# A change to a kernel

A Trainium2 kernel in raw Bass. Each change is traced through the code before it is run; then its result is given, and at the end why.

## The inputs

From the reference program:

~~~python
kernel_name = 'mk_flamingo_gated_d4_seqx_r4_8a89f1'
~~~

The reference program's inputs, by name, type and shape:

~~~text
x: float32 [8, 256, 256]
ctx_768: float32 [8, 256, 192]
mask_BxS_bk0: bool [8, 256]
g_xattn: float32 [4]
g_ffn: float32 [4]
L0_xattn_Wv: float32 [128, 256]
L0_xattn_bv: float32 [128]
L0_xattn_Wt: float32 [128, 192]
L0_xattn_bt: float32 [128]
L0_ffn_router_w: float32 [8, 256]
L0_ffn_router_b: float32 [8]
L0_ffn_w1: float32 [8, 256, 1024]
L0_ffn_b1: float32 [8, 1024]
L0_ffn_w2: float32 [8, 1024, 256]
L0_ffn_b2: float32 [8, 256]
L0_ffn_gamma: float32 [256]
L0_ffn_beta: float32 [256]
L1_xattn_Wq: float32 [256, 256]
L1_xattn_Wkv: float32 [512, 192]
L1_ffn_Wg: float32 [8, 256]
L1_ffn_W1: float32 [8, 682, 256]
L1_ffn_W2: float32 [8, 682, 256]
L1_ffn_W3: float32 [8, 256, 682]
L2_xattn_w_q: float32 [256, 1024]
L2_xattn_w_k: float32 [192, 1024]
L2_xattn_w_v: float32 [192, 1024]
L2_xattn_w_o: float32 [1024, 256]
L2_xattn_b_o: float32 [256]
L2_ffn_gate_w: float32 [8, 256]
L2_ffn_gate_bias: float32 [8]
L2_ffn_w1: float32 [8, 256, 256]
L2_ffn_w3: float32 [8, 256, 256]
L2_ffn_w2: float32 [8, 256, 256]
L2_ffn_sw1: float32 [512, 256]
L2_ffn_sw3: float32 [512, 256]
L2_ffn_sw2: float32 [256, 512]
L3_xattn_Wq: float32 [256, 256]
L3_xattn_bq: float32 [256]
L3_xattn_Wk: float32 [192, 256]
L3_xattn_bk: float32 [256]
L3_xattn_Wv: float32 [192, 256]
L3_xattn_bv: float32 [256]
L3_xattn_Wo: float32 [256, 256]
L3_xattn_bo: float32 [256]
L3_ffn_g_info: float32 [12, 2, 256]
L3_ffn_W_qkv: float32 [256, 768]
L3_ffn_W_proj: float32 [256, 256]
L3_ffn_b_proj: float32 [256]
~~~

## The kernel

This version passes the check below. Parts that the changes do not touch are left out, as marked.

~~~python
import math
from collections import defaultdict
from contextlib import ExitStack
import concourse.bass as bass
from concourse import mybir
F32 = mybir.dt.float32
U8 = mybir.dt.uint8
I32 = mybir.dt.int32
F32R = mybir.dt.float32r
ALU = mybir.AluOpType
ACT = mybir.ActivationFunctionType
AXX = mybir.AxisListType.X
RMAX = bass.bass_isa.ReduceOp.max
P = 128
B, S, D = 8, 256, 256
T = S // P
NT = B * T
DC = D // P
# ... lines 19 to 23 left out
ROWS = 256
NBLK = NT * P // ROWS
# ... lines 26 to 28 left out
BLOCKS = 8 * XROWS // ROWS + 16
F1T = -(-F1 // P)
F2 = 256
NE = 8
# ... lines 33 to 43 left out
class Attn:
    def __init__(self, name, d, qscale):
# ... lines 46 to 52 left out
        self.jobs = [j % 7 for j in range(12)]
        self.fills = self.groups // 2
class Packed:
    def __init__(self, name, qscale, mask=False, bias=False, clip=False, proj=False, own=False):
# ... lines 57 to 73 left out
        self.total = {"ct": 16 * B * ctx, "cs": 2 * B * ctx, "xs": 2 * B, "ws": 6, "qs": 2 * B, "ks": 2 * B,
# ... lines 75 to 82 left out
L1X = Packed("l1x", 0.25, mask=True)
L2X = Attn("l2x", 64, 0.125)
L3X = Packed("l3x", 0.25, bias=True, clip=True, proj=True)
L3F = Packed("l3f", 0.25, proj=True, own=True)
class Mix:
    def __init__(self, name, f, ring, cuts, slots, shared):
        self.name, self.f, self.ring, self.cuts, self.slots, self.shared = name, f, ring, cuts, slots, shared
        self.ft = -(-f // P)
        self.up = expert_size(f) - self.ft * D
        self.parts = len(cuts)
        self.first = NBLK if shared else 0
        self.jobs = [tuple(range(shared))] * self.first + [(shared + k,) for k in range(NE + DYN)]
        self.sets = shared + NE + DYN
        self.tiles = [[(w, h) for w in job for h in range(self.ft)] for job in self.jobs]
        self.a0 = [sum(len(t) for t in self.tiles[:k]) for k in range(len(self.jobs) + 1)]
# ... lines 98 to 105 stand in the diff
        for q in range(4):
            self.total[f"gt{q}"] = 16 * 2 * NT // 4
        for q in range(4):
            self.total[f"xg{q}"] = 16 * len(range(q, NE + DYN, 4))
            self.total[f"ys{q}"] = 16 * len(range(q, NE + DYN, 4))
        for q in range(ring):
            for part in range(self.parts):
                self.total[f"w{q + ring * part}"] = 16 * len(range(q, self.sets, ring))
            self.total[f"wd{q}"] = 16 * len(range(q, self.sets, ring))
    def columns(self, part):
        return slice(0 if part == 0 else self.cuts[part - 1], self.cuts[part])
    def part_of(self, h):
        return next(k for k, c in enumerate(self.cuts) if min((h + 1) * 2 * DC * P, self.up) <= c)
    def loaded(self, w, part):
        q = f"w{w % self.ring + self.ring * part}"
        return q, self.base[q] + 16 * (w // self.ring + 1)
    def down_loaded(self, w):
        q = f"wd{w % self.ring}"
        return q, self.base[q] + 16 * (w // self.ring + 1)
# ... lines 125 to 158 left out
def build(nc, a, out, layers=8):
    ctx = ExitStack()
    with ctx:
# ... lines 162 to 168 left out
        bank = [ctx.enter_context(nc.psum_tensor(f"bank{k}", [P, 512], F32)) for k in range(8)]
# ... lines 170 to 193 left out
        EW = expert_size(F1)
# ... lines 195 to 221 left out
        def halves_of(hi, lo):
            parts = [t.rearrange("p (w c f) -> p w c f", w=3, c=DC) for t in (hi, lo)]
            return [[t[:, w, :, :] for t in parts] for w in range(3)]
# ... lines 225 to 227 left out
        ew = under("ew", [P, 2, EW])
        ewl = sb("ewl", [P, 2, EW], F32R)
        w2 = under("w2", [P, 2, EW])
        ewh = sb("ewh", [P, 2, EW], F32R)
        n2q, n2k = DC * L2X.groups * P, L2X.kt * L2X.groups * P
        n2v, n2o = L2X.kt * L2X.width, L2X.width // P * D
        wq["l2x"] = w2[:, 0, 0:n2q].rearrange("p (c f) -> p c f", c=DC)
        wk["l2x"] = w2[0:L2X.kdim, 0, n2q:n2q + n2k].rearrange("p (c f) -> p c f", c=L2X.kt)
        wv["l2x"] = w2[0:L2X.kdim, 1, 0:n2v].rearrange("p (c f) -> p c f", c=L2X.kt)
        wo["l2x"] = w2[:, 1, n2v:n2v + n2o].rearrange("p (c f) -> p c f", c=L2X.width // P)
        w01 = ew[:, 0, 0:DC * F0 // 2 * 2].rearrange("p (c f) -> p c f", c=DC)
        w02 = ew[:, 1, 0:F0 // P * D].rearrange("p (c f) -> p c f", c=F0 // P)
        def set_of(e, s, w):
            flat = e[:, :, :].rearrange("p u w -> p (u w)")
            o = w % s.ring * expert_size(s.f)
            return flat[:, o:o + expert_size(s.f)]
        def weights(e, s, w, part):
            return set_of(e, s, w)[:, s.columns(part)]
# ... lines 246 to 253 stand in the diff
        arena = under("arena", [P, ARENA])
        split = sb("split", [P, ARENA], F32R)
        xn = sb("xn", [P, T, D])
        xt = sb("xt", [P, DC, S])
        ct = sb("ct", [CK, 2, S])
        bst = sb("bst", [P, T, 6]); mv = sb("mv", [P, T, 2]); rstd = sb("rstd", [P, T])
        o = [0]
        def cut(n):
            o[0] += n
            return arena[:, o[0] - n:o[0]]
        q8 = cut(8 * S).rearrange("p (g s) -> p g s", g=8)
        qT = q8
        kT = cut(8 * S).rearrange("p (g s) -> p g s", g=8)
        v = cut(T * NH * 64).rearrange("p (t n) -> p t n", t=T)
        prob = [cut(512) for _ in range(3)]
        probT = [cut(512) for _ in range(8)]
        oTs = cut(8 * S).rearrange("p (g s) -> p g s", g=8)
        on = [sb(f"on{t}", [P, D]) for t in range(T)]
        xt2 = arena[:, ARENA - DC * S:ARENA].rearrange("p (c s) -> p c s", c=DC)
        xtb = [xt, xt2]
        guided = 1200
        sq = [arena[:, guided + k * 512:guided + (k + 1) * 512] for k in range(2)]
        gprod = arena[:, guided + 1024:guided + 1536]
        ssq, ssg, inv, inv2 = (arena[:, guided + 2048 + k * NT * NH:guided + 2048 + (k + 1) * NT * NH] for k in range(4))
        hid0 = arena[:, 0:F0 // P * S].rearrange("p (c s) -> p c s", s=S)
        class Room:
            pass
        rooms = {}
        for s in (L1F, L2F):
            r = rooms[s.name] = Room()
            o[0] = 0
# ... lines 285 to 292 stand in the diff
            assert o[0] <= ARENA, (o[0], ARENA)
            r.back = arena[:, 0:2 * NT * D].rearrange("p (t d) -> p t d", d=D)
        assert o[0] <= ARENA, (o[0], ARENA)
        scr = sb("scr", [P, NT * NE * NE])
        sil = [sb(f"sil{k}", [P, ROWS]) for k in range(4)]
        tmp = scr[:, 0:D]
        z = scr[:, D:2 * D]
        nmax = sb("nmax", [P, NH + 1, T])
        esum = sb("esum", [P, NH, T])
        rec = sb("rec", [P, NH])
        recs = sb("recs", [P, T, NH])
        idle = sb("idle", [P, 3])
        pidle = sb("pidle", [P, 1])
        norms = sb("norms", [P, 2 * T])
        diag = probT[0][:, 0:T * P].rearrange("p (t q) -> p t q", t=T)
# ... lines 308 to 321 left out
        tri = sb("tri", [P, NE, NE])
        sim = sb("sim", [P, NT]); regm = sb("regm", [P, NT]); ss = sb("ss", [P, 4 * NH])
        qk4 = sb("qk4", [P, NT, 4])
        qp, kp = qk4[:, :, 0:2], qk4[:, :, 2:4]
        mrow = sb("mrow", [P, 2, S])
        bm = sb("bm", [P, NH]); rsel = sb("rsel", [P, P]); wcol = sb("wcol", [P, 1])
        def xnb(b, t):
            return xn[:, t, :] if b == 0 else on[t][:, :]
        names = ("x_in", "w0_in", "w0f_in", "att_in", "consts", "tanh", "phase", "out_done", "w3_in", "w2a_in", "w2b_in",
                 "xn", "xnT", "xt", "rq", "rd", "zero")
        g = {n: sem(n) for n in names}
        def group(p, *ns):
            return {n: sem(f"{p}_{n}") for n in ns}
        ph = {"l2x": group("l2x", "ct", "q", "k", "v", "qc", "kc", "vc", "s", "mx", "e", "pT", "pTc", "pv", "oc", "dve",
                           "y", "yr", "pn", "psum")}
# ... lines 337 to 344 stand in the diff
        for s in (L1X, L3X, L3F):
            ph[s.name] = pk
        for s, then in ((L1X, L3X), (L3X, L3F)):
            then.base.update((n, s.base[n] + s.total[n]) for n in s.total)
        table = nc.dram_tensor("rows_by_expert", (BLOCKS, ROWS, D), F32, kind="Internal").ap()
        block = ctx.enter_context(nc.Block())
        n_phase = {"l0x": 1, "l0f": 2, "l1x": 3, "l1f": 4, "l2x": 5, "l2f": 6, "l3x": 7, "sim": 8, "l3f": 9}
        order = [["l0x"], ["l0f"], ["l1x"], ["l1f"], ["l2x"], ["l2f"], ["l3x"], ["sim", "l3f"]]
        run = [n for l in order[:layers] for n in l]
        attn = {s.name: s for s in (L2X,)}
        packs = {s.name: s for s in (L1X, L3X, L3F)}
        asked, requests = {}, 0
        for n, one in (("l0x", 1 + B), ("l0f", 1 + B), ("l1x", B), ("l1f", 1), ("l2x", B), ("l2f", 1), ("l3x", B),
                       ("sim", 2)):
            asked[n] = requests
# ... lines 360 to 365 left out
        def entered(name, n):
            return n + (n_phase[name] - 1) * B
        @block.sync
        def _(sp):
# ... lines 370 to 382 left out
            def load_set(s, w, src, free_up=None, free_down=None):
# ... lines 384 to 394 left out
                for part in range(s.parts):
                    sp.dma_start(weights(ew, s, w, part), src[:, s.columns(part)]).then_inc(mo[s.loaded(w, part)[0]], 16)
                if free_down:
                    sp.wait_ge(mo["y"], free_down)
                sp.dma_start(set_of(ew, s, w)[:, s.up:], src[:, s.up:]).then_inc(mo[s.down_loaded(w)[0]], 16)
            def first_experts(s, src):
                sp.wait_ge(g["phase"], n_phase[s.name] - 1 - (1 if s.shared else 0))
                for w in range(s.ring):
                    load_set(s, w, src)
            def experts(s, src):
                m, r, at = mo, rooms[s.name], s.base
                def block(k):
                    e = k - s.first
                    if e < NE:
                        return slice(e * (XROWS // ROWS), e * (XROWS // ROWS) + 1)
                    return bass.ds(sp.value_load(dyni[0:1, 1, e - NE:e - NE + 1], min_val=0, max_val=BLOCKS - 1), 1)
                def rows_for(k):
# ... lines 412 to 416 left out
                    if e >= 4:
                        sp.wait_ge(m["tp"], at["tp"] + k - 3)
# ... lines 419 to 423 left out
                for k, job in enumerate(s.jobs):
                    e = k - s.first
                    if s.first <= k + 3 < len(s.jobs):
                        rows_for(k + 3)
                    if e >= -1:
                        for w in job:
                            if w + s.ring < s.sets:
                                load_set(s, w + s.ring, src, at["a"] + s.a0[k + 1], at["y"] + k + 1)
                    if e >= 0:
                        to = block(k)
                        sp.wait_ge(m["yo"], at["yo"] + k + 1)
                        sp.dma_start(table[to, :, :].rearrange("o (t p) d -> p (o t) d", p=P), r.y[e % 4])\
                            .then_inc(m[f"ys{e % 4}"], 16)
            def packing(s):
# ... lines 438 to 448 left out
                def rows_of(pack, hl, j, parts, done):
                    for slot, part in enumerate(parts):
                        r0 = 64 * j + 16 * slot
                        sp.dma_start(pack[r0:r0 + 16, :, :].bitcast(F32), hl[:, part, j, :].bitcast(F32)).then_inc(done, 16)
# ... lines 453 to 508 left out
        def _(pool):
# ... lines 510 to 539 left out
            for e in range(NE):
                for row, value in enumerate((e * XROWS, e * (XROWS // ROWS) + 1)):
                    nc.gpsimd.memset(ebase[:, row, e:e + 1], float(value)).then_inc(g["consts"], 1)
                    done[0] += 1
            for e in range(16):
                for row, value in enumerate((e, NE * XROWS // ROWS + e, e * ROWS)):
# ... lines 546 to 573 left out
            def split_packed(s):
                at = s.base["ws"]
                for w, r in enumerate((P, s.kdim, s.kdim)):
                    high = w16[s.name][w][0]
                    nc.gpsimd.tensor_copy(high[0:r, :, :], raw[s.name][0:r, w, :, :]).then_inc(pk["ws"], 1)
                pool.wait_ge(pk["ws"], at + 3)
                for w, r in enumerate((P, s.kdim, s.kdim)):
                    high, low = w16[s.name][w]
                    nc.gpsimd.tensor_tensor(low[0:r, :, :], raw[s.name][0:r, w, :, :], high[0:r, :, :], ALU.subtract)\
                        .then_inc(pk["ws"], 1)
            def packing(s):
# ... lines 585 to 598 left out
                def parts(dst, src, done, k):
                    nc.gpsimd.tensor_copy(dst[:, 0, :, :], src).then_inc(m[done], 1)
                    pool.wait_ge(m[done], at[done] + 2 * k + 1)
                    nc.gpsimd.tensor_tensor(dst[:, 1, :, :], src, dst[:, 0, :, :], ALU.subtract).then_inc(m[done], 1)
# ... lines 603 to 608 left out
                def context(n):
# ... lines 610 to 612 left out
                    parts(cT16, ct[:, :, :], "cs", n)
                def with_bias(n):
                    pool.wait_ge(g["xn"], entered(s.name, n) * T + T)
# ... lines 616 to 630 left out
                for n in range(-3, B + 1):
# ... lines 632 to 634 left out
                    for h in range(NH):
                        if s.clip and 0 <= n < B and by_pool(h + 1) > by_pool(h):
                            clamp(n, h)
                        if h == 4 and ahead:
                            filled("xT", n + 3)
                            parts(xT16, xt[:, :, :], "xs", n + 3)
                        if h == 9 and ahead:
                            filled("q", n + 3)
                            if n + 3 > 0:
                                pool.wait_ge(m["pq"], at["pq"] + s.loads * (n + 3))
                            parts(qhl, qf[:, :, :], "qs", n + 3)
                        if h == 10 and n + 4 < B and not s.own:
                            root({"asked": asked[s.name]}, n + 5, rstd[:, :], rstd[:, :], mhalf[:, 0:T])
                        if h == 12 and ahead:
                            filled("k", n + 3)
                            if n + 3 > 0:
                                pool.wait_ge(m["pk"], at["pk"] + s.loads * (n + 3))
                            parts(khl, kf[:, :, :], "ks", n + 3)
                        if h == 13 and s.proj and n + 4 < B:
# ... lines 654 to 674 stand in the diff
                    for w in range(2):
# ... lines 676 to 683 stand in the diff
                    split_packed(L3F)
                if not s.shared:
                    for sem_, jobs, pairs in (("w2b_in", 22, later2[2:4]), ("w2a_in", 23, later2[0:2])):
                        pool.wait_ge(m["a"], at["a"] + s.a0[jobs])
                        for dst, src in pairs:
                            pool.dma_start(dst, src).then_inc(g[sem_], 16)
                for q in range(4):
                    pool.wait_ge(m[f"ys{q}"], at[f"ys{q}"] + s.total[f"ys{q}"])
                for t in range(NT):
                    for w in range(2):
                        nc.gpsimd.indirect_dma_start(
                            r.back[:, 2 * t + w, :], None, all_rows,
                            bass.IndirectOffsetOnAxis(ap=sli[:, w, t:t + 1], axis=0)).then_inc(m[f"gt{t // 4}"], 16)
                if not s.shared:
                    for dst, src in later:
# ... lines 699 to 738 left out
        def _(dve):
# ... lines 740 to 767 left out
            def normalise(n, b):
                for t in range(T):
                    r = bass.ds(n * T + t, 1)
                    ts(xnb(b, t), x[:, n * T + t, :], mva[:, r, 0], rstda[:, r],
                       ALU.subtract, ALU.mult).then_inc(g["xn"], 1)
# ... lines 773 to 802 left out
            def feed_forward():
# ... lines 804 to 806 left out
                def step(n, b, first, last):
# ... lines 808 to 817 left out
                    for t in range(T):
                        ch.link(ts(zs[t], zs[t], mv[:, t, 0:1], rstd[:, t:t + 1], ALU.subtract, ALU.mult))
# ... lines 820 to 824 left out
            def attention(s, gi):
# ... lines 826 to 836 left out
                def front(n):
                    dve.wait_ge(g["rd"], m["asked"] + n + 1)
                    dve.wait_ge(g["xnT"], entries(s.name, n))
                    for t in range(T):
                        ts(xn[:, t, :], x[:, n * T + t, :], mv[:, t, 0:1], rstd[:, t:t + 1],
                           ALU.subtract, ALU.mult).then_inc(g["xn"], 1)
                def projected(n):
                    for j in range(s.qjobs):
                        dve.wait_ge(m["q"], n * s.qjobs + j + 1)
                        src = bank[s.jobs[j]][:, :].rearrange("p (k s) -> p k s", k=2)
# ... lines 847 to 887 left out
            def packing(s, gi):
# ... lines 889 to 906 left out
                def normal(n):
# ... lines 908 to 911 left out
                    for t in range(T):
                        r = n * T + t
                        mean, scale = (mva[:, r, 0:1], rstda[:, r:r + 1]) if s.own else (mv[:, t, 0:1], rstd[:, t:t + 1])
                        ts(xn[:, t, :], x[:, r, :], mean, scale, ALU.subtract, ALU.mult).then_inc(g["xn"], 1)
# ... lines 916 to 920 left out
                def maxima(n, c):
# ... lines 922 to 931 left out
                    for t in range(T):
                        ins = tt(nmhl[:, c, t, :, 1, :], nmf[:, c, t, :, :], nmhl[:, c, t, :, 0, :], ALU.subtract)
# ... lines 934 to 1036 left out
            def mixture(s, gi):
# ... lines 1038 to 1040 left out
                for t in range(NT):
                    ts(r.all[:, t, :], x[:, t, :], mva[:, t, 0:1], rstda[:, t:t + 1], ALU.subtract, ALU.mult)\
                        .then_inc(g["xn"], 1)
# ... lines 1044 to 1048 left out
                ch.link(tt(sel[:, :, :], lg[:, :, :], gmv.broadcast_to(full), ALU.subtract))
# ... lines 1050 to 1071 left out
                ch.link(tt(second[:, :, :], lg[:, :, :], larger[:, :, :], ALU.subtract))
# ... lines 1073 to 1081 left out
                part = [scr[:, w * NT * NE:(w + 1) * NT * NE].rearrange("p (t e) -> p t e", e=NE) for w in range(3)]
# ... lines 1083 to 1089 left out
                ch.link(tt(part[2], bank[1][:, 0:NT * NE].rearrange("p (t e) -> p t e", e=NE),
                           ebase[:, 0:1, :].broadcast_to(full), ALU.add))
                ch.link(tt(part[2][:, 1:NT, :], part[2][:, 1:NT, :], upto[0][:, 0:NT - 1, :], ALU.add))
                for w in range(2):
                    ins = tt(part[w], part[2], both[w][:, :, :], ALU.mult)
                ch.link(ins)
                for w in range(2):
                    ins = V.tensor_reduce(slf[:, w, :], part[w], AXX, ALU.add)
                ch.link(ins)
                ch.link(V.tensor_copy(sli[:, :, :], slf[:, :, :]))
                V.memset(idle[:, 0:1], 0.0).then_inc(m["sl"], 1)
# ... lines 1101 to 1111 left out
                ch.link(V.tensor_reduce(start, p3[0][:, 0:NE, :], AXX, ALU.add))
                ch.link(tt(end, start, extra, ALU.add))
                ch.link(tt(value, ebase[:, 1, :], start, ALU.subtract))
                ch.link(tt(p3[0], e3(end, 16), d3(dbase[:, 0, :], 16), ALU.is_le))
                ch.link(tt(p3[1], e3(start, 16), d3(dbase[:, 0, :], 16), ALU.is_le))
                ch.link(tt(p3[1], p3[1], p3[0], ALU.subtract))
                ch.link(tt(p3[2], e3(value, 16), d3(dbase[:, 0, :], 16), ALU.add))
                ch.link(tt(p3[2], p3[2], p3[1], ALU.mult))
                ch.link(V.tensor_reduce(dynf[:, 0, :], p3[0], AXX, ALU.add))
                ch.link(V.tensor_reduce(dynf[:, 1, :], p3[2], AXX, ALU.add))
                ch.link(stt(unused, dynf[:, 0, :], NE - 0.5, dbase[:, 1, :], ALU.is_gt, ALU.mult))
                ch.link(tt(dynf[:, 1, :], dynf[:, 1, :], unused, ALU.add))
                ch.link(ts(dynf[:, 0, :], dynf[:, 0, :], NE - 1.0, None, ALU.min))
                ch.link(V.tensor_copy(dyni[:, :, :], dynf[:, :, :]))
                V.memset(idle[:, 0:1], 0.0).then_inc(m["dy"], 1)
# ... lines 1127 to 1136 stand in the diff
                    c0 = ROWS if rr.start == 0 else 0
                    if n >= s.slots:
                        dve.wait_ge(m["y"], at["y"] + s.job_of[n - s.slots] + 1)
# ... lines 1140 to 1153 stand in the diff
                        dve.wait_ge(m["y"], at["y"] + k + 1)
                        rows = x[:, 2 * k:2 * k + 2, :]
                        stt(rows, bank[4 + k % 2][:, :].rearrange("p (t d) -> p t d", t=2), tgf[:, gi:gi + 1], rows,
                            ALU.mult, ALU.add).then_inc(m["yo"], 1)
                for t in range(NT):
                    if t % 4 == 0:
                        dve.wait_ge(m[f"gt{t // 4}"], at[f"gt{t // 4}"] + 16 * 8)
                    for w in range(2):
                        ch.link(stt(x[:, t, :], r.back[:, 2 * t + w, :], gw[:, w, t:t + 1], x[:, t, :], ALU.mult, ALU.add))
                s.total["dve"] = ch.k
                if not s.shared:
                    L2F.base["dve"] = at["dve"] + ch.k
                V.memset(idle[:, 0:1], 0.0).then_inc(g["phase"], 1)
            def guide():
                ch = Chain(dve, sm["dve"])
# ... lines 1169 to 1243 left out
        def _(act):
            A = nc.scalar.activation
            def copy(dst, src):
                return A(dst, src, ACT.Copy)
            def turned(name, n, b=0, first_bank=6):
                act.wait_ge(g["xnT"], entries(name, n) + 1)
                copy(xtb[b][:, :, :], bank[first_bank + b][:, :].rearrange("p (c s) -> p c s", c=DC))\
                    .then_inc(g["xt"], 1)
# ... lines 1252 to 1271 left out
            def attention(s):
                m = ph[s.name]
                def front(n):
                    act.wait_ge(g["xnT"], entries(s.name, n) + 1)
                    copy(xt[:, :, :], bank[7][:, :].rearrange("p (c s) -> p c s", c=DC)).then_inc(g["xt"], 1)
                def projected(n):
                    for j in range(s.qjobs):
                        act.wait_ge(m["k"], n * s.qjobs + j + 1)
                        copy(kT[:, 2 * j:2 * j + 2, :],
                             bank[s.jobs[s.qjobs + j]][:, :].rearrange("p (k s) -> p k s", k=2)).then_inc(m["kc"], 1)
                    for j in range(s.vjobs):
                        act.wait_ge(m["v"], n * s.vjobs + j + 1)
                        copy(v[:, j // 2, (j % 2) * 512:(j % 2 + 1) * 512], bank[s.jobs[2 * s.qjobs + j]][:, :])\
                            .then_inc(m["vc"], 1)
                def gathered(n, f):
                    act.wait_ge(m["pv"], n * s.groups + 2 * f + 2)
                    copy(oTs[:, 2 * f:2 * f + 2, :], bank[5 + f % 2][:, :].rearrange("p (k s) -> p k s", k=2))\
# ... lines 1289 to 1314 left out
            def packing(s):
# ... lines 1316 to 1322 left out
                def turned(n):
# ... lines 1324 to 1326 left out
                    copy(xt[:, :, :], halves(src)).then_inc(done, 1)
                def projected(what, n, dst, used, bias):
# ... lines 1329 to 1334 left out
                    else:
                        ins = copy(dst[:, :, :], halves(src))
                    ins.then_inc(done, 1)
                def values(n):
                    src, done = made("v", n)
                    copy(v16[n % 4][:, :, :].rearrange("p t (h e) -> p t h e", h=NH)[:, :, :, 0:16],
                         src[:, :].rearrange("p (t h e) -> p t h e", t=T, h=NH)).then_inc(done, 1)
                def maxima(n, c):
# ... lines 1343 to 1345 left out
                    copy(nmT[c][:, :], src[0:16, 0:S]).then_inc(done, 1)
                def gathered(n, f):
# ... lines 1348 to 1350 left out
                    copy(oT16[:, 2 * f:2 * f + 2, :], halves(bank[4])).then_inc(m["oc"], 1)
# ... lines 1352 to 1363 left out
                def register_turned(n):
# ... lines 1365 to 1367 left out
                    copy(pXT[:, :, :], src[:, 0:T * NX].rearrange("p (t q) -> p t q", t=T)).then_inc(done, 1)
                def outputs_turned(n):
# ... lines 1370 to 1372 left out
                    copy(onT[:, :, :], src[:, :].rearrange("p (k q) -> p k q", k=T * DC)).then_inc(done, 1)
                def registers(n):
# ... lines 1375 to 1379 left out
                    for j in range(2):
                        to = qx[64 * j:64 * j + 48, :].rearrange("p (r c) -> p r c", c=NX + 2)[:, :, 0:NX]
                        copy(to.rearrange("p r (g k) -> p r g k", k=NH)[:, :, :, j],
                             qpack[n % 3][64 * j:64 * j + 48, :, 0:NREG]).then_inc(m["rx"], 1)
                if s.own:
                    act.wait_ge(m["mr"], 1)
                    copy(mrow[:, :, :].rearrange("p k s -> p (k s)"), bank[4][:, :]).then_inc(m["mc"], 1)
# ... lines 1387 to 1405 left out
                        if h == 10 and 0 <= n < B:
                            gathered(n, 0)
                        if h == 10 and 0 <= n + 1 < B:
                            maxima(n + 1, 0)
                        if h == 12 and ahead:
                            projected("k", n + 3, kf, "ks", bk3)
                        if h == 13 and s.proj and 0 <= n - 1 < B:
                            outputs_turned(n - 1)
                        if h == 14 and s.own and 0 <= n + 1 < B:
                            registers(n + 1)
            def mixture(s):
                m, r, at = mo, rooms[s.name], s.base
                for n in range(B):
                    if n >= 2:
                        act.wait_ge(m["lg"], at["lg"] + n - 1)
# ... lines 1421 to 1429 stand in the diff
                    act.wait_ge(m["a"], at["a"] + n + 1)
                    if n >= 4:
                        act.wait_ge(m["hid"], at["hid"] + n - 3)
                    A(sil[n % 4][rr, :], bank[n % 4][0:rr.stop - rr.start, 0:ROWS], ACT.Silu).then_inc(m["sil"], 1)
                def results(k):
                    e = k - s.first
                    act.wait_ge(m["y"], at["y"] + k + 1)
# ... lines 1437 to 1450 stand in the diff
                        results(k)
            def guide():
                turned("sim", 0)
                def step(n, b, first, last):
                    if not last:
                        turned("sim", n + 1, 1 - b)
                    act.wait_ge(sm["prod"], n + 1)
                    if not first:
                        act.wait_ge(sm["qc"], n + 1)
                    A(sq[b], bank[b][:, :], ACT.Square).then_inc(sm["sq"], 1)
                steps(act, step)
                act.wait_ge(sm["sums"], 1)
                A(inv, ssq, ACT.Sqrt).then_inc(sm["sqrt"], 1)
            act.wait_ge(g["w0_in"], 16 * 6)
            A(tgx[:, :], gates_x[:, :], ACT.Tanh).then_inc(g["tanh"], 1)
# ... lines 1466 to 1468 left out
            act.dma_start(table.rearrange("b s d -> (b s) d").rearrange("(p k) d -> p k d", p=P),
                          mrow[:, 0:1, :].broadcast_to([P, BLOCKS * ROWS // P, D])).then_inc(g["zero"], 16)
# ... lines 1471 to 1483 left out
        def _(pe):
            mm, tr = nc.tensor.matmul, nc.tensor.transpose
            def mm3(out_, ab, cd, start, stop):
                (ah, al), (bh, bl) = ab, cd
                mm(out_, al, bh, start=start, stop=False)
                mm(out_, ah, bl, start=False, stop=False)
                return mm(out_, ah, bh, start=False, stop=stop)
            def turn(name, n, b=0, first_bank=6):
                pe.wait_ge(g["xn"], entered(name, n) * T + T)
# ... lines 1493 to 1497 left out
            def similarity():
                turn("l0x", 0)
                def rows(n):
                    pe.wait_ge(l0x["dg"], n + 1)
                    for t in range(T):
                        ins = mm(bank[5][:, t * P:(t + 1) * P], ones[:, :], diag[:, t, :], start=True, stop=True)
                    ins.then_inc(l0x["rows"], 1)
                def step(n, b, first, last):
                    if not last:
                        if not first:
                            pe.wait_ge(g["xt"], n)
                        turn("l0x", n + 1, 1 - b)
                    pe.wait_ge(g["xt"], n + 1)
                    pe.wait_ge(l0x["ct"], n * 16 + 16)
                    for c in range(DC):
                        mm(bank[0][:, 0:S], w0v[:, c, :], xtb[b][:, c, :], start=c == 0, stop=c == DC - 1)
                    for c in range(2):
                        ins = mm(bank[1][:, 0:S], w0t[:, c, :], ct[:, c, :], start=c == 0, stop=c == 1)
# ... lines 1516 to 1520 left out
                    for t in range(T):
                        mm(bank[2 + b][:, t * S:(t + 1) * S], qT[:, 0, t * P:(t + 1) * P], qT[:, 1, :],
                           start=True, stop=True)
                    for k in range(2):
                        for t in range(T):
                            c = k * T + t
                            ins = mm(bank[4][:, c:c + 1], kT[:, k, t * P:(t + 1) * P], ones[:, 0:1], start=True, stop=True)
# ... lines 1528 to 1530 left out
            def feed_forward():
                nj = F0 // P
                turn("l0f", 0, 0, 4)
                def step(n, b, first, last):
                    pe.wait_ge(g["xt"], entries("l0f", n) + 1)
                    for j in range(nj):
                        if j >= 4:
                            pe.wait_ge(l0f["hc"], n * nj + j - 3)
                        for c in range(DC):
                            ins = mm(bank[j % 4][:, 0:S], w01[:, c, j * P:(j + 1) * P], xtb[b][:, c, :],
# ... lines 1541 to 1547 left out
                    for t in range(T):
                        for j in range(nj):
                            ins = mm(bank[6 + t][:, 0:D], hid0[:, j, t * P:(t + 1) * P], w02[:, j, :],
# ... lines 1551 to 1553 left out
            def attention(s):
                m = ph[s.name]
                w_q, w_k, w_v = wq[s.name], wk[s.name], wv[s.name]
                def front(n):
                    pe.wait_ge(g["xn"], entered(s.name, n) * T + T)
                    for t in range(T):
                        for c in range(DC):
                            ins = tr(bank[7][:, c * S + t * P:c * S + (t + 1) * P], xn[:, t, c * P:(c + 1) * P],
                                     ident[:, :])
                    ins.then_inc(g["xnT"], 1)
                def project(n):
                    pe.wait_ge(g["xt"], entries(s.name, n) + 1)
                    pe.wait_ge(m["ct"], n * 16 + 16)
                    for w, what, kt_, of, mk in ((w_q, "q", DC, xt, 0), (w_k, "k", s.kt, ct, 1)):
                        for j in range(s.qjobs):
# ... lines 1569 to 1571 left out
                            for k in range(2):
                                gr = 2 * j + k
                                dst = bank[s.jobs[job]][:, k * S:(k + 1) * S]
                                for c in range(kt_):
                                    ins = mm(dst, w[:, c, gr * P:(gr + 1) * P], of[:, c, :], start=c == 0, stop=c == kt_ - 1)
# ... lines 1577 to 1579 left out
                    for j in range(s.vjobs):
# ... lines 1581 to 1586 left out
                        for c in range(s.kt):
                            ins = mm(bank[s.jobs[job]][:, :], ct[:, c, t * P:(t + 1) * P], w_v[:, c, c0:c0 + 512],
                                     start=c == 0, stop=c == s.kt - 1)
                        ins.then_inc(m["v"], 1)
                def scores(n, h):
# ... lines 1592 to 1595 left out
                    for t in range(T):
                        ins = mm(bank[h % 3][:, t * S:(t + 1) * S], qT[r0:r0 + 64, gr, t * P:(t + 1) * P],
# ... lines 1598 to 1611 left out
                def values(n, gr):
# ... lines 1613 to 1617 left out
                    for kt in range(T):
                        for j in range(s.per):
                            h = gr * s.per + j
                            r0 = j * s.rows
                            ins = mm(bank[5 + gr // 2 % 2][r0:r0 + s.d, gr % 2 * S:(gr % 2 + 1) * S],
# ... lines 1623 to 1644 left out
                def finish(n):
                    pe.wait_ge(m["oc"], (n + 1) * s.fills)
                    for t in range(T):
                        for c in range(s.groups):
                            ins = mm(bank[7][:, t * S:(t + 1) * S], oTs[:, c, t * P:(t + 1) * P],
# ... lines 1650 to 1664 left out
            def packing(s):
# ... lines 1666 to 1676 left out
                def turned(n):
                    pe.wait_ge(g["xn"], entered(s.name, n) * T + T)
                    to, done = room("xT", n)
                    for t in range(T):
                        for c in range(DC):
                            ins = tr(to[:, c * S + t * P:c * S + (t + 1) * P], xn[:, t, c * P:(c + 1) * P], ident[:, :])
                    ins.then_inc(done, 1)
                def across(what, n, j, w, of, r):
# ... lines 1685 to 1688 left out
                    for c in range(DC):
                        ins = mm3(to[:, j * S:(j + 1) * S], [t[0:r, c, j * P:(j + 1) * P] for t in w],
# ... lines 1691 to 1700 left out
                def values_of(n, t):
# ... lines 1702 to 1705 left out
                    for c in range(DC):
                        ins = mm3(to[:, t * D:(t + 1) * D], [keyed[:, u, c, t * P:(t + 1) * P] for u in range(2)],
# ... lines 1708 to 1717 left out
                def heads_of(n, h):
                    i = n * NH + h
                    if 0 <= n + 1 < B:
# ... lines 1721 to 1728 left out
                        for t in range(T):
                            ins = mm(bank[h % 2][:, t * S:(t + 1) * S], q[rows, r, t * P:(t + 1) * P], k[rows, r, :],
                                     start=True, stop=True)
                        ins.then_inc(m["s"], 1)
                    if 0 <= n < B:
# ... lines 1734 to 1742 left out
                        for t in range(T):
                            ins = mm(bank[2 + h % 2][:, t * S:(t + 1) * S], k[rows, r, t * P:(t + 1) * P], q[rows, r, :],
                                     start=True, stop=True)
                        ins.then_inc(m["st"], 1)
                def values(n, gr):
# ... lines 1748 to 1759 left out
                    for kt in range(T):
                        for j in range(4):
                            h = gr * 4 + j
                            ins = mm(bank[4][j * 32:j * 32 + s.vs, gr % 2 * S:(gr % 2 + 1) * S],
# ... lines 1764 to 1781 left out
                def finish(n):
                    filled("w", n)
                    to, done = room("y", n)
                    for t in range(T):
                        for c in range(DC):
                            ins = mm(to[:, t * D:(t + 1) * D], onT[:, t * DC + c, :], wo[s.name][:, c, :],
                                     start=c == 0, stop=c == DC - 1)
                    ins.then_inc(done, 1)
                def register_scores(n):
                    pe.wait_ge(m["rx"], at["rx"] + 2 * n + 2)
                    to, done = room("rs", n)
                    for r in range(8):
                        ins = mm(to[0:NX, 0:S], qx[:, r * NX:(r + 1) * NX], kpack[n % 3][:, r, :], start=r == 0, stop=r == 7)
# ... lines 1795 to 1801 left out
                def register_values(n):
                    filled("rt", n)
                    to, done = room("ro", n)
                    for t in range(T):
                        ins = mm(to[0:NX, 0:NH * s.vs], pXT[:, t, :], v16[n % 4][:, t, :], start=t == 0, stop=t == T - 1)
                    ins.then_inc(done, 1)
                def registers(n):
                    filled("ro", n)
                    to, done = room("rg", n)
                    mm(to[:, 0:D], rsel[0:NX, :], onx[0:NX, :], start=True, stop=True).then_inc(done, 1)
                pe.wait_ge(g["phase"], n_phase[s.name] - 1)
                pe.wait_ge(m["ws"], at["ws"] + 6)
                if s.bias:
                    pe.wait_ge(m["bv"], 1)
                    for c in range(DC):
                        ins = mm(bank[4][:, 0:D], scr[:, c * P:(c + 1) * P], wo[s.name][:, c, :], start=c == 0, stop=c == DC - 1)
                    ins.then_inc(m["bp"], 1)
                if s.own:
                    for i in range(NT):
                        r0, c0 = 32 * (i % 4), i // 4 * P
                        ins = mm(bank[4][r0:r0 + 4, c0:c0 + P], qk4[:, i, :], ident[:, :], start=True, stop=True)
# ... lines 1823 to 1860 left out
            def mixture(s, wg):
                m, r, at = mo, rooms[s.name], s.base
                name = s.name
                def logits(n):
                    pe.wait_ge(g["xt"], entries(name, n) + 1)
                    for t in range(T):
                        for c in range(DC):
                            ins = mm(bank[0][:, (n * T + t) * NE:(n * T + t + 1) * NE], xtb[n % 2][:, c, t * P:(t + 1) * P],
                                     wg[:, c, :], start=c == 0, stop=c == DC - 1)
                    ins.then_inc(m["lg"], 1)
                for n in range(B):
                    pe.wait_ge(g["xn"], entered(name, n) * T + T)
                    if n >= 2:
                        pe.wait_ge(g["xt"], entries(name, n) - 1)
                    for t in range(T):
                        for c in range(DC):
                            ins = tr(bank[6 + n % 2][:, c * S + t * P:c * S + (t + 1) * P],
                                     r.all[:, n * T + t, c * P:(c + 1) * P], ident[:, :])
                    ins.then_inc(g["xnT"], 1)
                    if n > 0:
                        logits(n - 1)
                logits(B - 1)
                pe.wait_ge(m["mk"], at["mk"] + 1)
                mm(bank[1][:, 0:NT * NE], strict[:, :], lg[:, :, :].rearrange("p t e -> p (t e)"), start=True, stop=True)
                mm(bank[1][:, NT * NE:2 * NT * NE], ones[:, :], lg[:, :, :].rearrange("p t e -> p (t e)"), start=True, stop=True)\
                    .then_inc(m["rk"], 1)
                def turned(k):
                    if k < s.first:
                        src = r.all[:, 2 * k:2 * k + 2, :]
                    else:
                        q, n = s.rows_in(k)
# ... lines 1892 to 1898 stand in the diff
                        for t in range(2):
                            ins = tr(bank[6 + k % 2][:, c * ROWS + t * P:c * ROWS + (t + 1) * P],
                                     src[:, t, c * P:(c + 1) * P], ident[:, :])
                    ins.then_inc(m["tp"], 1)
# ... lines 1903 to 1917 stand in the diff
                        q, n = s.down_loaded(w)
                        pe.wait_ge(m[q], n)
                    pe.wait_ge(m["hid"], at["hid"] + s.a0[k + 1])
                    if k >= 2:
                        pe.wait_ge(m["yo"], at["yo"] + k - 1)
                    for q in range(2):
                        for n, (w, h) in enumerate(s.tiles[k]):
                            rr = hidden_rows(s.f, h)
                            ins = mm(bank[4 + k % 2][:, q * D:(q + 1) * D],
                                     r.hid[(s.a0[k] + n) % s.slots][rr, q * P:(q + 1) * P],
                                     expert_down(s, w)[rr, h, :], start=n == 0, stop=n == len(s.tiles[k]) - 1)
                    ins.then_inc(m["y"], 1)
                turned(0)
                turned(1)
                up(0, 0)
                for k in range(len(s.jobs)):
                    for i in range(1, len(s.tiles[k])):
                        up(k, i)
                    if k + 2 < len(s.jobs):
                        turned(k + 2)
                    if k + 1 < len(s.jobs):
                        up(k + 1, 0)
                    down(k)
            def guide():
                turn("sim", 0)
                def step(n, b, first, last):
                    if not last:
                        pe.wait_ge(g["xt"], entries("sim", n))
                        turn("sim", n + 1, 1 - b)
                    pe.wait_ge(g["xt"], entries("sim", n) + 1)
                    if not first:
                        pe.wait_ge(sm["qc"], n)
                    for t in range(T):
                        for c in range(DC):
                            ins = mm(bank[b][:, t * D:(t + 1) * D], xtb[b][:, c, t * P:(t + 1) * P], wqs[:, c, :],
# ... lines 1953 to 1974 left out
def kernel(**inputs):
# ... lines 1976 to 1984 left out
    def per_expert(w1, w2, w3):
        f = w1.shape[0]
        full, end, half = f // P * P, f % P, P // 2
        down = np.zeros((-(-f // P) * P, D), w1.dtype)
        down[0:full] = w3.T[0:full]
        parts = [rows(w[h:h + P].T, DC) for h in range(0, full, P) for w in (w1, w2)]
        if end:
            ends = np.zeros((P, D), w1.dtype)
            ends[0:end], ends[half:half + end] = w1[full:], w2[full:]
            down[full + half:full + half + end] = w3.T[full:]
            parts.append(rows(ends.T, DC))
        return np.concatenate([p.reshape(P, -1) for p in parts + [rows(down, -(-f // P))]], axis=1)
# ... lines 1997 to 2037 left out
~~~

## The check

Each version is built for the chip and then run in the instruction-level simulator with its race detector on. The run must end, and the outputs must be finite and agree with the reference within bounds. A version can fail by a data race, a semaphore race, a deadlock, NaN or inf, wrong values, a read of memory that it has not written, or a refusal by the build. The simulator fills memory that was never written with NaN and refuses most reads of bytes that still belong to an earlier tile.

## Change 1, to the kernel above

~~~diff
--- before.py
+++ after.py
@@ -98,8 +98,7 @@
         self.job_of = [k for k, t in enumerate(self.tiles) for _ in t]
         self.base = defaultdict(int)
         self.total = {"lg": B, "gd": 1, "ga": 1, "rk": 1, "mk": 1, "sl": 1, "dy": 1, "sc": 16 * 2 * NT,
-                      "wh": self.parts * self.sets, "ws": self.parts * self.sets,
-                      "tp": len(self.jobs), "xh": len(self.jobs), "xl": len(self.jobs), "y": len(self.jobs),
+                      "tp": len(self.jobs), "xh": len(self.jobs), "y": len(self.jobs),
                       "yo": len(self.jobs)}
         for n in ("a", "sil", "hid"):
             self.total[n] = self.a0[-1]
@@ -246,8 +245,7 @@
         def expert_up(s, w, h, c):
             whole = (h + 1) * P <= s.f
             o = (h * 2 * DC + c) * P
-            return [[set_of(e, s, w)[:, o + k * DC * P:o + k * DC * P + P] for e in (ewh, ewl)]
-                    for k in range(2 if whole else 1)]
+            return [set_of(ew, s, w)[:, o + k * DC * P:o + k * DC * P + P] for k in range(2 if whole else 1)]
         def expert_down(s, w):
             return set_of(ew, s, w)[:, s.up:].rearrange("p (h d) -> p h d", d=D)
         ARENA = 16 * S + T * NH * 64 + (3 + 8) * 512 + 8 * S
@@ -285,8 +283,7 @@
             r.all = cut(NT * D).rearrange("p (t d) -> p t d", d=D)
             r.hid = [cut(ROWS) for _ in range(s.slots)]
             n = o[0]
-            r.xt = [[split[:, n + k * 1024 + w * 512:n + k * 1024 + w * 512 + 512].rearrange("p (c s) -> p c s", c=DC)
-                     for w in range(2)] for k in range(2)]
+            r.xt = [arena[:, n + k * 512:n + k * 512 + 512].rearrange("p (c s) -> p c s", c=DC) for k in range(2)]
             o[0] += 2048
             r.rows = [cut(2 * D).rearrange("p (t d) -> p t d", d=D) for _ in range(4)]
             r.y = [cut(2 * D).rearrange("p (t d) -> p t d", d=D) for _ in range(4)]
@@ -337,8 +334,8 @@
         l0x = group("l0x", "fin", "ct", "vt", "vtc", "dots", "dg", "rows", "dve")
         l0f = group("l0f", "yc", "h", "hc", "y", "dve")
         mo = group("mo", "lg", "gd", "ga", "rk", "mk", "sl", "dy", "sc", "gt0", "gt1", "gt2", "gt3",
-                   "w0", "w1", "w2", "w3", "w4", "wd0", "wd1", "wd2", "wd3", "wd4", "wh", "ws", "xg0", "xg1", "xg2", "xg3",
-                   "ys0", "ys1", "ys2", "ys3", "tp", "xh", "xl", "a", "sil", "hid", "y", "yo", "dve")
+                   "w0", "w1", "w2", "w3", "w4", "wd0", "wd1", "wd2", "wd3", "wd4", "xg0", "xg1", "xg2", "xg3",
+                   "ys0", "ys1", "ys2", "ys3", "tp", "xh", "a", "sil", "hid", "y", "yo", "dve")
         L2F.base.update(L1F.total)
         sm = group("sim", "q", "sq", "qc", "prod", "sums", "sqrt", "dve", "pool")
         pk = group("pk", *L1X.total, "dve", "mr", "mc", "qi", "bv", "bp")
@@ -654,21 +651,9 @@
                             with_bias(n + 4)
             def mixture(s):
                 m, r, at = mo, rooms[s.name], s.base
-                def split_set(w):
-                    for part in range(s.parts):
-                        q, n = s.loaded(w, part)
-                        k = w * s.parts + part
-                        whole, low, high = (weights(t, s, w, part) for t in (ew, ewl, ewh))
-                        pool.wait_ge(m[q], n)
-                        nc.gpsimd.tensor_copy(high, whole).then_inc(m["wh"], 1)
-                        pool.wait_ge(m["wh"], at["wh"] + k + 1)
-                        nc.gpsimd.tensor_tensor(low, whole, high, ALU.subtract).then_inc(m["ws"], 1)
                 all_rows = table.rearrange("b s d -> (b s) d")
                 pool.wait_ge(g["phase"], n_phase[s.name] - 1)
                 root({"asked": asked[s.name]}, 1, rstda[:, :], rstda[:, :], mhalf[:, 0:NT])
-                pool.wait_ge(g["xn"], entered(s.name, 0) * T + NT)
-                for w in range(s.ring):
-                    split_set(w)
                 pool.wait_ge(g["zero"], 16)
                 pool.wait_ge(m["sl"], at["sl"] + 1)
                 for t in range(NT):
@@ -676,8 +661,6 @@
                         nc.gpsimd.indirect_dma_start(
                             all_rows, bass.IndirectOffsetOnAxis(ap=sli[:, w, t:t + 1], axis=0), r.all[:, t, :], None)\
                             .then_inc(m["sc"], 16)
-                for w in range(s.ring, s.sets):
-                    split_set(w)
                 if s.shared:
                     pool.wait_ge(g["w3_in"], 16 * 3)
                     split_packed(L3X)
@@ -1127,10 +1110,6 @@
                 for w in range(2):
                     ch.link(tt(part[w], sel[:, :, :], both[w][:, :, :], ALU.mult))
                     ch.link(V.tensor_reduce(gw[:, w, :], part[w], AXX, ALU.add))
-                def low_part(k):
-                    high, low = r.xt[k % 2]
-                    dve.wait_ge(m["xh"], at["xh"] + k + 1)
-                    tt(low, bank[6 + k % 2][:, :].rearrange("p (c s) -> p c s", c=DC), high, ALU.subtract).then_inc(m["xl"], 1)
                 def hidden(k, i):
                     n, h = s.a0[k] + i, s.tiles[k][i][1]
                     rr = hidden_rows(s.f, h)
@@ -1140,14 +1119,10 @@
                     dve.wait_ge(m["sil"], at["sil"] + n + 1)
                     tt(r.hid[n % s.slots][rr, :], sil[n % 4][rr, :], bank[n % 4][rr, c0:c0 + ROWS], ALU.mult)\
                         .then_inc(m["hid"], 1)
-                low_part(0)
-                low_part(1)
                 hidden(0, 0)
                 for k in range(len(s.jobs)):
                     for i in range(1, len(s.tiles[k])):
                         hidden(k, i)
-                    if k + 2 < len(s.jobs):
-                        low_part(k + 2)
                     if k + 1 < len(s.jobs):
                         hidden(k + 1, 0)
                     if k < s.first:
@@ -1421,9 +1396,9 @@
                     turned(s.name, n, n % 2)
                 act.wait_ge(m["gd"], at["gd"] + 1)
                 A(sel[:, :, :], sel[:, :, :], ACT.Exp).then_inc(m["ga"], 1)
-                def high_part(k):
+                def turned_rows(k):
                     act.wait_ge(m["tp"], at["tp"] + k + 1)
-                    copy(r.xt[k % 2][0], bank[6 + k % 2][:, :].rearrange("p (c s) -> p c s", c=DC)).then_inc(m["xh"], 1)
+                    copy(r.xt[k % 2], bank[6 + k % 2][:, :].rearrange("p (c s) -> p c s", c=DC)).then_inc(m["xh"], 1)
                 def silu(k, i):
                     n = s.a0[k] + i
                     rr = hidden_rows(s.f, s.tiles[k][i][1])
@@ -1437,14 +1412,14 @@
                     if e >= 4:
                         act.wait_ge(m[f"ys{e % 4}"], at[f"ys{e % 4}"] + 16 * (e // 4))
                     copy(r.y[e % 4], bank[4 + k % 2][:, :].rearrange("p (t d) -> p t d", d=D)).then_inc(m["yo"], 1)
-                high_part(0)
-                high_part(1)
+                turned_rows(0)
+                turned_rows(1)
                 silu(0, 0)
                 for k in range(len(s.jobs)):
                     for i in range(1, len(s.tiles[k])):
                         silu(k, i)
                     if k + 2 < len(s.jobs):
-                        high_part(k + 2)
+                        turned_rows(k + 2)
                     if k + 1 < len(s.jobs):
                         silu(k + 1, 0)
                     if k >= s.first:
@@ -1892,7 +1867,7 @@
                         pe.wait_ge(m[q], n)
                         src = r.rows[(k - s.first) % 4]
                     if k >= 2:
-                        pe.wait_ge(m["xl"], at["xl"] + k - 1)
+                        pe.wait_ge(m["xh"], at["xh"] + k - 1)
                     else:
                         pe.wait_ge(g["xt"], entries(name, B))
                     for c in range(DC):
@@ -1903,15 +1878,16 @@
                 def up(k, i):
                     w, h = s.tiles[k][i]
                     n = s.a0[k] + i
-                    pe.wait_ge(m["ws"], at["ws"] + w * s.parts + s.part_of(h) + 1)
+                    q, landed = s.loaded(w, s.part_of(h))
+                    pe.wait_ge(m[q], landed)
                     if i == 0:
-                        pe.wait_ge(m["xl"], at["xl"] + k + 1)
+                        pe.wait_ge(m["xh"], at["xh"] + k + 1)
                     if n >= 4:
                         pe.wait_ge(m["hid"], at["hid"] + n - 3)
                     for half in range(2 if hidden_rows(s.f, h).start == 0 else 1):
                         for c in range(DC):
-                            ins = mm3(bank[n % 4][:, half * ROWS:(half + 1) * ROWS], expert_up(s, w, h, c)[half],
-                                      [t[:, c, :] for t in r.xt[k % 2]], c == 0, c == DC - 1)
+                            ins = mm(bank[n % 4][:, half * ROWS:(half + 1) * ROWS], expert_up(s, w, h, c)[half],
+                                     r.xt[k % 2][:, c, :], start=c == 0, stop=c == DC - 1)
                     ins.then_inc(m["a"], 1)
                 def down(k):
                     for w in s.jobs[k]:
~~~

### Trace

1. Hunks in order.
   - `Mix.total`: drops `wh`, `ws` and `xl`.
   - `expert_up`: returns plain slices of `ew` instead of pairs from `ewh`/`ewl`.
   - `r.xt`: two 512-column views of `arena` at `n` instead of four views of `split`; `o[0] += 2048` stays.
   - `mo` group: loses `wh`, `ws`, `xl`.
   - Pool `mixture`: loses `split_set`, its calls, and the wait on `g["xn"]`.
   - DVE `mixture`: loses `low_part`, with its wait on `xh`, its read of `bank[6 + k % 2]` and its increment of `xl`.
   - ACT: `high_part` becomes `turned_rows` and writes `r.xt[k % 2]`.
   - PE `turned`: waits on `xh` instead of `xl`.
   - PE `up`: waits on the load semaphore and on `xh`, and issues one `mm` on banks `n % 4` instead of `mm3`.

2. Names. The printed code has no remaining use of `m["wh"]`, `m["xl"]` or the mixture's `m["ws"]`; `pk["ws"]` belongs to `Packed` and stays. Lines 384 to 394 of `load_set` are left out, so nothing is concluded from them.

3. Operands of the new matmul. Stationary: `set_of(ew, s, w)[:, o + k*DC*P : ... + P]`, 128 partitions by 128 columns. Moving: `r.xt[k % 2][:, c, :]`, 128 by 256. Output: 256 fp32 columns of one bank, 1 KiB of the 2 KiB bank. With `c` running 0, 1, `start` is on c=0 and `stop` on c=1. The two halves run one after the other on disjoint columns, so no open group is cleared. Legal by shape, and the plain form keeps more precision than the split did.

4. Does `r.xt` stay inside its reservation? Slot 0 is `n..n+512`, slot 1 is `n+512..n+1024`, and 2048 columns are reserved. The views do not reach `r.rows`. Closed.

5. Are the weights present when PE reads them? `up` waits on `s.loaded(w, part)`, for example `base + 16` for w=0, the full count of that DMA. The next DMA on that semaphore and slot is `load_set(w + ring)`, called with `at["a"] + s.a0[k + 1]` as `free_up`. That value is reached after every `up` of job k. The left-out start of `load_set` holds the wait itself; the argument handed to it is unchanged.

6. Can `r.xt[k % 2]` be overwritten under PE? ACT's `turned_rows(2)` waits on `tp >= at + 3`, which the transposes of `turned(2)` give. PE issues `turned(k + 2)` after all the `up(k, i)`, and the Trainium skill's TensorE page states that matmuls start and complete in program order. So job 0's reads are done. The bank 6 transposes of `turned(2)` wait on `xh >= at + 1`, meaning ACT has read bank 6 for job 0. With `low_part` gone ACT is the only reader. The last job behaves alike.

7. Pool lost its wait on `g["xn"]`. Are the scatters from `r.all` still ordered? Pool waits on `sl`, given by DVE after `part[2]` uses the rank counts of `bank[1]`. Those come from PE, which had waited on `g["xn"]` for every n up to B-1 before its transposes. That path covers the writes of `r.all`.

8. What else did `xl` order? In the old DVE program `low_part(0)` stood after the whole routing chain, just ahead of `hidden(0, 0)`. The old `up(0, 0)` waited on `xl >= at + 1`, so no `up` could begin before DVE had finished routing. The new `up(0, 0)` waits on `xh`, which ACT gives. Question: does anything still hold the first `up` calls until DVE has read the routing banks?

9. The banks involved. PE writes `bank[1][:, 0:NT*NE]` (128 columns) and `bank[1][:, NT*NE:2*NT*NE]`, then increments `rk`. DVE later reads `ch.link(tt(part[2], bank[1][:, 0:NT * NE]..., ebase..., ALU.add))`. The up tiles use `bank[n % 4]`, so n=1 writes `bank[1]`, columns 0 to 511 for a whole tile.

10. L1F, with `shared` zero and `first = 0`. `turned(0)` takes `src = r.rows[0]` after a wait on a gather semaphore. The rows come from `table`, filled by Pool's scatters after `sl`, and `sl` follows the `part[2]` read on the DVE chain. That read of `bank[1]` is therefore covered here.

11. The shared mixture. `if not s.shared: L2F.base["dve"] = ...` shows that L1F is the unshared one, and the `if s.shared` branch on Pool serves L2F. There `first = NBLK = 16 * 128 / 256 = 8`, so job 0 takes `src = r.all[:, 0:2, :]`, with no gather and no `sl`. The other wait of `turned(0)` is `g["xt"] >= entries(name, B)`, already met by the logits.

12. Follow L2F by hand. PE issues the two count matmuls, increments `rk`, then runs `turned(0)` and `turned(1)` into banks 6 and 7. ACT waited on `gd` and did its Exp. The Exp input `sel` comes from the logits in `lg`, and `gd` carries no dependency on `rk`. ACT then meets `tp >= at + 1`, copies, and increments `xh` to `at + 1`. PE `up(0, 0)` passes: the weights were requested by `first_experts` at phase 4 and `xh` is met. It writes `bank[0]`. The next tile, n=1, waits on its weights, and on `xh` (as `up(1, 0)`) if job 0 had one tile. The `hid` wait begins at n=4. It writes `bank[1]` with `start=True`.

13. DVE at that time is released by `rk` and has still to read `bank[1]`. No wait of PE, ACT or SP on the path of step 12 comes from DVE after that read: `sl`, `dy`, `hid` and `yo` are absent for n=1. Could `sil` or `a` help? Those are downstream of `up`. Nothing orders the DVE read before the PE write, and the PSUM page of the Trainium skill says such accesses to one bank and quadrant by two engines collide. The removed `xl` wait was the ordering.

14. Remaining place: the `bank[0]` logits are consumed into `lg` before `gd`-dependent work, since PE's count matmul reads the masked `lg` after `mk`. So n=0 is less exposed than n=1. Pool reaching `split_packed(L3X)` earlier is gated by `w3_in`; the tensors behind it are partly left out.

15. Weighing. Operands, slots, loads and the `r.xt` rotation hold. The unordered pair is the PE write of `bank[1]` by the second up tile of L2F against DVE's routing reads of `bank[1]`. It exists on every schedule, since no semaphore connects the two; corrupted routing would only be its consequence. The forecast is that the race detector reports a data race on that PSUM bank.

Verdict before the run: it fails with a data race (chance of passing: 8 in 100).

### Result

The version failed with a data race.

~~~text
PsumBankConflict: PSUM bank conflict (core 0): PE WRITE(bank1) and the earlier DVE READ(bank1) both use PSUM bank 1, partitions 0-31, and nothing orders them: the earlier instruction is DVE instruction #1396 and engine PE is only synchronized with DVE instructions through #1392.
Prior Instruction I-6288 : DVE TensorCopy wait:S[mo_rk]>=2 out=[dt.float32@scr_set+384:[[1024, 128], [1, 128]]] in=[dt.float32@bank1_set+128:[[512, 128], [1, 128]]]  update:S[mo_dve]++1
Current Instruction I-15417 :  PE Matmult wait:S[mo_w0]>=208 out=[dt.float32@bank1_set:[[512, 128], [1, 256]]] in=[dt.float32@arena_set+7680:[[13824, 128], [1, 256]], dt.float32@ew_set+512:[[8704, 128], [1, 128]]] start_tensor_calc=True stop_tensor_calc=False tile_size=(128, 128) tile_position=(0, 0) 
~~~

## Trying a fix

Step 13 found this fault. DVE instruction #1396, the TensorCopy behind `mo_rk` >= 2, reads `bank1_set+128`; PE is ordered with DVE only through #1392, yet its Matmult with `mo_w0` >= 208 writes that bank. One `dy` wait before `up(0, 0)` covers the routing reads.

~~~diff
--- before.py
+++ after.py
@@ -1906,4 +1906,5 @@
                 turned(0)
                 turned(1)
+                pe.wait_ge(m["dy"], at["dy"] + 1)
                 up(0, 0)
                 for k in range(len(s.jobs)):
~~~

DVE raises `dy` after its linked routing chain, including both uses of `bank[1]`, so every up tile is ordered behind them. That chain needs `rk`, which PE has already issued, and nothing that PE issues later, so no cycle appears, and the count of one per mixture fits `total`. The remaining risk is a second hidden fault: Pool now reaches `split_packed(L3X)` earlier, and its buffers or the left-out load waits may have relied on the removed splits. Chance of passing: 77 in 100.

The patched version passed the check.

The run confirms that the `dy` wait orders the routing reads before PE's first up tile, and the earlier `split_packed(L3X)` brought no second fault; the patched version was not run on a chip. It cures the fault but orders more than needed: `sl` already follows the printed `bank[1]` read, so PE also waits for the block arithmetic, on which no first up tile depends. That the TensorCopy precedes `dy` rested on a left-out line.

## Why change 1 failed

The rule that decides is the bank check's, and the PSUM page of the Trainium skill agrees: two engines on one bank and quadrant at once give `PSUM_COLLISION`, status 1004 and wrong reads. Before the change, `low_part(0)` stood behind DVE's routing work and raised the `xl` that `up(0, 0)` waited on. A chip is exposed when the two accesses overlap, and also when PE's write lands before DVE's read, which then takes matmul results for the routing counts; how often either happens was not measured.

The trace in hindsight. The trace's forecast was right. Steps 11 to 13 decided it: `r.all` as L2F's source, then no wait from DVE behind n=1.

The result names the TensorCopy of columns 128 to 255, whose source line is left out. The trace quoted the printed `part[2]` read of columns 0 to 127 and spoke of routing reads generally; both reads belong to the same gap, and the patched version passes with one wait ahead of `up(0, 0)`.

Step 12's claim that `gd` does not depend on `rk` rests on left-out lines, and the result fits it. Step 10 leans on the left-out body of `rows_for`, and step 5 on that of `load_set`. Step 3's remark on precision was a guess. The result settles that job 0 has a second tile, h=1, which step 12 had left open.

To carry over. When a removed stage carried a semaphore that a consumer waited on, check what earlier work on that engine the wait also ordered, especially reads of PSUM banks that the consumer reuses, and check each variant whose first jobs bypass the other ordering path.
